# A change to a kernel

A Trainium2 kernel in raw Bass for eight cores. Each change is traced through the code before it is run; then its result is given, and at the end why.

## The inputs

From the reference program:

~~~python
kernel_name = 'mk_flamingo_gated_d2_seqx_r4_c56b54'
~~~

The reference program's inputs, by name, type and shape, before any split over the cores:

~~~text
x: float32 [16, 112, 256]
ctx_768: float32 [16, 375, 192]
mask_BxS2_bk0: bool [16, 375]
g_xattn: float32 [2]
g_ffn: float32 [2]
L0_xattn_ln_x_g: float32 [192]
L0_xattn_ln_x_b: float32 [192]
L0_xattn_ln_l_g: float32 [256]
L0_xattn_ln_l_b: float32 [256]
L0_xattn_qn_g: float32 [64]
L0_xattn_kn_g: float32 [64]
L0_xattn_Wq: float32 [256, 256]
L0_xattn_Wkv: float32 [512, 192]
L0_xattn_Wlkv: float32 [512, 256]
L0_xattn_Wo: float32 [256, 256]
L0_xattn_bo: float32 [256]
L0_ffn_gate_query: float32 [16, 256]
L0_ffn_log_temp: float32 []
L0_ffn_w1: float32 [16, 256, 1024]
L0_ffn_b1: float32 [16, 1024]
L0_ffn_w2: float32 [16, 1024, 256]
L0_ffn_b2: float32 [16, 256]
L1_xattn_Wq: float32 [256, 256]
L1_xattn_bq: float32 [256]
L1_xattn_Wk: float32 [192, 256]
L1_xattn_bk: float32 [256]
L1_xattn_Wv: float32 [192, 256]
L1_xattn_bv: float32 [256]
L1_xattn_Wo: float32 [256, 256]
L1_xattn_bo: float32 [256]
L1_ffn_attn_norm_w: float32 [256]
L1_ffn_ffn_norm_w: float32 [256]
L1_ffn_wq: float32 [256, 256]
L1_ffn_wk: float32 [256, 256]
L1_ffn_wv: float32 [256, 256]
L1_ffn_wo: float32 [256, 256]
L1_ffn_router_w: float32 [256, 8]
L1_ffn_w1: float32 [8, 256, 512]
L1_ffn_w3: float32 [8, 256, 512]
L1_ffn_w2: float32 [8, 512, 256]
L1_ffn_freqs_cis: float32 [512, 16]
~~~

## The kernel

This version passes the check below. Parts that the changes do not touch are left out, as marked.

~~~python
from contextlib import ExitStack
import concourse.bass as bass
from concourse import mybir
F32 = mybir.dt.float32
F16 = mybir.dt.float16
U8 = mybir.dt.uint8
ALU = mybir.AluOpType
ACT = mybir.ActivationFunctionType
AX = mybir.AxisListType
CORES = 8
B_ALL = 16
B = B_ALL // CORES
S, D = 112, 256
C, CD = 375, 192
CT, CP = 3, 125
CF = CD // 2
DC = D // 128
# ... lines 18 to 21 left out
HG = 128 // PAD
E0, F0, CAP = 16, 1024, 64
SINKHORN = 6
# ... lines 25 to 28 left out
HIGH_BY = ["dve" if e >= RING and p == 3 else "act" for e in range(E0) for p in range(PIECES)]
LOW_BY = ["dve" if e >= RING and (p == 3 or (p == 2 and e % 2)) else "pool" for e in range(E0) for p in range(PIECES)]
LOADS = {"xa0": (0, 4), "route": (4, 6), "ex0": (6, E0)}
EARLY = {"xa0": range(0, 12), "route": range(12, RING * PIECES)}
M_STAGED = 2
M_LOADS = {"xa1": (0, 3), "sa": (3, 6), "ex1": (6, E1)}
M_PIECES = {"xa1": range(0, 3), "sa": range(3, 3 * 4), "ex1": range(3 * 4, 3 * E1)}
LN_EPS = 1e-5
RMS_EPS = 1e-6
# ... lines 38 to 46 stand in the diff
    ROWS[_name] = (sum(n for _, n in ROWS.values()), _n)
NCOLS = sum(n for _, n in COLS.values())
NROWS = sum(n for _, n in ROWS.values())
def widen(ap, axis, n):
    ap = ap.unsqueeze(axis)
    shape = list(ap.shape)
    shape[axis] = n
    return ap.broadcast_to(shape)
class Chain:
    def __init__(self, eng, sem, base=0):
        self.eng, self.sem, self.base, self.n = eng, sem, base, 0
    def __call__(self, instruction):
        self.n += 1
        instruction.then_inc(self.sem, 1)
        self.eng.wait_ge(self.sem, self.base + self.n)
class Core:
    def __init__(self, nc, inputs, out):
        self.nc, self.inp, self.out = nc, inputs, out
        self.stack, self.w0_stack, self.xa1_stack = ExitStack(), ExitStack(), ExitStack()
# ... lines 66 to 70 left out
    def col(self, name, c=0, n=1, parts=128):
        at = COLS[name][0] + c
        return self.cols[0:parts, at:at + n]
    def row(self, name, c=0, n=None, parts=S):
        at, width = ROWS[name]
        return self.rows[0:parts, at + c:at + c + (width - c if n is None else n)]
class Stage:
    def __init__(self, core, name):
        self.core, self.nc, self.name, self.stack = core, core.nc, name, ExitStack()
# ... lines 80 to 84 left out
    def sb(self, name, shape, dt=F32):
        return self.stack.enter_context(self.nc.sbuf_tensor(f"{self.name}_{name}", shape, dt))
    def bank(self, name, dt=F32, cols=512):
        return self.stack.enter_context(self.nc.psum_tensor(f"{self.name}_{name}", [128, cols], dt))
    def sem(self, name):
        self.core.spent.append(self.nc.alloc_semaphore(name=f"{self.name}_{name}"))
        return self.core.spent[-1]
def after(eng, sem, value):
    if not (isinstance(value, int) and value <= 0):
        eng.wait_ge(sem, value)
def nth(order, what, b, j=0):
    return [e for e in order if e[0] == what].index((what, b, j)) + 1
XA0_FRONT = [
    ("norm", 0, 0), ("cT", 0, 0), ("cT", 0, 1), ("xT", 0, 0), ("norm", 1, 0), ("kv", 0, 0), ("lat", 0, 0), ("once", 0, 0),
    ("kv", 0, 1), ("kv", 0, 2), ("cT", 1, 0), ("ssc", 0, 0), ("cT", 1, 1), ("xT", 1, 0), ("ssl", 0, 0), ("kv", 1, 0),
# ... lines 100 to 111 left out
XA0_PROJ = [e for e in XA0_ORDER if e[0] in ("xT", "kv", "lat")]
def xa0_at(what, b, j=0):
    return nth(XA0_ORDER, what, b, j)
def l0_xattn_stage(core):
    nc, inp = core.nc, core.inp
    def keep(name, shape, dt=F32):
        return core.stack.enter_context(nc.sbuf_tensor(name, shape, dt))
    core.stored = core.stack.enter_context(nc.semaphore("stored"))
    core.x = keep("x_tokens", [S, B, D])
    core.x_sums = keep("x_sums", [S, B, 6])
    core.ident = keep("ident", [128, 128])
    core.cols = keep("cols", [128, NCOLS])
# ... lines 124 to 130 stand in the diff
    with Stage(core, "xa0") as st:
        ctx = st.sb("ctx", [CP, B, CT, CD])
        csums = st.sb("csums", [CP, B, CT, 6])
        cmom, cve, crstd = st.sb("cmom", [CP, B, CT, 2]), st.sb("cve", [CP, B, CT]), st.sb("crstd", [CP, B, CT])
        xmom, xve, xrstd, xve2 = st.sb("xmom", [S, B, 2]), st.sb("xve", [S, B]), st.sb("xrstd", [S, B]), st.sb("xve2", [S, B])
        wkv_room = st.sb("wkv", [CP, 2, 2 * D])
# ... lines 137 to 145 left out
        cT = st.sb("cT", [CF, B, 2, C])
        xT = st.sb("xT", [128, B, DC, S])
# ... lines 148 to 163 left out
        add = ctx[0:S, 0, :, :].rearrange("p t d -> p (t d)")[:, 0:D]
# ... lines 165 to 170 left out
        (x_in, rows_in, cols_in, ident_in, wkv_in, wl_in, wo_in, mask_in, gate_ready, half_ready, stats, var_ready,
# ... lines 172 to 175 left out
         gates_in) = (st.sem(n) for n in
# ... lines 177 to 181 left out
        ctx_in = [st.sem(f"ctx_in{b}") for b in range(B)]
        core.w_in = [st.sem(f"w_in{n}") for n in range(SLOTS0)]
        core.high = {engine: st.sem(f"high_{engine}") for engine in ("act", "dve")}
        core.low = {engine: st.sem(f"low_{engine}") for engine in ("pool", "dve")}
# ... lines 186 to 189 left out
        def kT_parts(b, j):
            to, of = kT[:, b, 2 * j:2 * j + 2, :], kT_bank(j)
            tiles = CT * (CP + 1)
            return ((to[:, :, 0:C].rearrange("p h (t s) -> p h t s", t=CT),
                     of[:, :, 0:tiles].rearrange("p h (t s) -> p h t s", t=CT)[:, :, :, 0:CP]),
                    (to[:, :, C:KEYS0], of[:, :, tiles:tiles + S]))
        def per_head(a):
            return a.rearrange("p (h d) -> p h d", d=HD0)
        with nc.Block() as block:
            @block.sync
            def _(sp):
                def context(b):
                    sp.dma_start(ctx[:, b, :, :], inp["ctx"][b, :, :].rearrange("(t p) d -> p t d", p=CP))\
                      .then_inc(ctx_in[b], 16)
                context(0)
                sp.dma_start(core.ident[:], inp["ident"]).then_inc(ident_in, 16)
                sp.dma_start(wkv, inp["w0kv"].rearrange("(c p) n -> p c n", p=CF)).then_inc(wkv_in, 16)
                sp.dma_start(wl[:], inp["w0l"].rearrange("(c p) n -> p c n", p=128)).then_inc(wl_in, 16)
                context(1)
                sp.dma_start(masks[:].rearrange("p b c -> p (b c)"), inp["mask"].broadcast_to([S, B * C]))\
# ... lines 210 to 221 stand in the diff
                pool.wait_ge(half_ready, 1)
                def power(out, x, parts, n):
                    pool.tensor_tensor(out, x, core.half[0:parts, 0:n], ALU.pow).then_inc(rstd_ready, 1)
                pool.wait_ge(var_ready, 1)
                power(crstd[:, 0, :], cve[:, 0, :], CP, CT)
                pool.wait_ge(var_ready, 2)
                power(xrstd[:], xve[:], S, B)
                pool.wait_ge(var_ready, 3)
                power(xve2[:], xve2[:], S, B)
                pool.wait_ge(var_ready, 4)
                power(crstd[:, 1, :], cve[:, 1, :], CP, CT)
                for j in EARLY["xa0"]:
                    split_low(core, pool, j)
            @block.vector
            def _(dve):
                def moments(n, out, sums_of, xs):
                    for k, x in enumerate(xs):
# ... lines 239 to 241 left out
                    for k in range(len(xs)):
                        last = dve.bn_aggr(out(k), sums_of(k))
                    last.then_inc(stats, 1)
                    dve.wait_ge(stats, n + 2)
                def context_moments(n, b):
                    dve.wait_ge(ctx_in[b], 16)
# ... lines 248 to 254 stand in the diff
                        dve.tensor_scalar(cn[:, b, t, :], ctx[:, b, t, :], cmom[:, b, t, 0:1], crstd[:, b, t:t + 1],
                                          ALU.subtract, ALU.mult).then_inc(cn_ready, 1)
                context_moments(0, 0)
                dve.wait_ge(x_in, 16)
                moments(2, lambda b: xmom[:, b, :], lambda b: core.x_sums[:, b, :], [core.x[:, b, :] for b in range(B)])
                dve.tensor_scalar(xve[:], xmom[:, :, 1], LN_EPS, None, ALU.add).then_inc(var_ready, 1)
                normalise_context(0)
                dve.wait_ge(rstd_ready, 2)
# ... lines 263 to 266 left out
                dve.tensor_scalar(xve2[:], xve2[:], LN_EPS, None, ALU.add).then_inc(var_ready, 1)
                context_moments(6, 1)
                for what, b, j in XA0_ORDER:
                    if what == "norm":
                        if b == 0:
                            dve.wait_ge(rstd_ready, 3)
# ... lines 273 to 276 left out
                        dve.tensor_scalar(xn[:, b, :], core.x[:, b, :], xmom[:, b, 0:1], xrstd[:, b:b + 1],
                                          ALU.subtract, ALU.mult).then_inc(cn_ready, 1)
                    if what == "once":
# ... lines 280 to 288 left out
                        dve.tensor_scalar(bo[:], core.row("bo0"), core.gate[0:S, 0:1], None, ALU.mult).then_inc(const, 1)
# ... lines 290 to 366 left out
            def _(act):
# ... lines 368 to 374 left out
                highs = iter(EARLY["xa0"])
                act.wait_ge(cols_in, 16)
                for what, b, j in XA0_ORDER:
                    if what == "cT":
                        act.wait_ge(cT_written, at("cT", b, j))
                        act.activation(cT[:, b, j, :], trans[j][0:CF, 0:C], ACT.Identity,
                                       scale=core.col("lnx_g", j, parts=CF),
                                       bias=core.col("lnx_b", j, parts=CF)).then_inc(cT_ready, 1)
                    if what in ("xT", "kv", "lat"):
                        bank = proj[XA0_PROJ.index((what, b, j)) % 2]
                    if what == "xT":
                        act.wait_ge(xT_written, at("xT", b))
                        for c in range(DC):
                            last = act.activation(xT[:, b, c, :], bank[:, c * S:(c + 1) * S], ACT.Identity,
                                                  scale=core.col("lnl_g", c), bias=core.col("lnl_b", c))\
# ... lines 390 to 393 left out
                    if what == "lat":
                        of = (slice(0, 2 * D), slice(2 * D, 3 * D))[j]
# ... lines 396 to 421 left out
                    if what == "sc":
                        i = at("sc", b, j)
                        act.wait_ge(scores_ready, i)
                        act.activation(probs[:, i % 3, :], scores[:, i % 3, :], ACT.Exp, scale=-1.0,
                                       bias=top[:, b, j:j + 1], accum_out=total[:, b, j:j + 1]).then_inc(probs_ready, 1)
# ... lines 427 to 436 left out
            def _(pe):
                idc, ids = core.ident[0:CP, 0:CP], core.ident[0:S, 0:S]
                pe.wait_ge(ident_in, 16)
                for what, b, j in XA0_ORDER:
                    if what in ("xT", "kv", "lat"):
                        use = XA0_PROJ.index((what, b, j))
                        bank = proj[use % 2]
                        for kind, ready in (("xT", xT_ready), ("kv", kv_ready), ("lat", lat_ready)):
                            if use >= 2 and XA0_PROJ[use - 2][0] == kind:
                                of = XA0_PROJ[use - 2]
# ... lines 447 to 468 left out
                    if what == "lat":
# ... lines 470 to 472 left out
                        of = (slice(0, 2 * D), slice(2 * D, 3 * D))[j]
# ... lines 474 to 500 left out
                    if what == "sc":
                        i, of = at("sc", b, j), slice(j * S, (j + 1) * S)
# ... lines 503 to 508 left out
                    if what == "pt":
# ... lines 510 to 518 left out
                        pe.transpose(o[0:S, CT * S:(CT + 1) * S], probs[:, i % 3, C:KEYS0], ids).then_inc(pt_written, 1)
# ... lines 520 to 542 left out
def load_weights(core, sp, first, last):
    for e in range(first, last):
        earlier = [n for n in range(e) if SLOT[n] == SLOT[e]]
# ... lines 546 to 548 left out
        sp.dma_start(staged[:, 0:W0].rearrange("p (c f) -> p c f", f=F0),
                     core.inp["w1"][e, :, :].rearrange("(c p) f -> p c f", p=128)).then_inc(core.w_in[SLOT[e]], 16)
        sp.dma_start(staged[:, W0:2 * W0].rearrange("p (c f) -> p c f", f=D),
                     core.inp["w2"][e, :, :].rearrange("(c p) f -> p c f", p=128)).then_inc(core.w_in[SLOT[e]], 16)
def made_by(engines, engine, j):
    return engines[:j + 1].count(engine)
def wait_split(core, eng, e):
    for engine, low in core.low.items():
        after(eng, low, made_by(LOW_BY, engine, (e + 1) * PIECES - 1))
def split_high(core, eng, j, used=None):
    e, p = divmod(j, PIECES)
    at = slice(p * 2 * W0 // PIECES, (p + 1) * 2 * W0 // PIECES)
    eng.wait_ge(core.w_in[SLOT[e]], 32 * (SLOT[:e + 1].count(SLOT[e])))
    if used is not None:
        after(eng, used, e - RING + 1)
    to, staged = core.w0[:, e % RING, 0, at], core.w_staged[SLOT[e]][:, at]
    made = eng.tensor_copy(to, staged) if HIGH_BY[j] == "dve" else eng.activation(to, staged, ACT.Copy)
    made.then_inc(core.high[HIGH_BY[j]], 1)
def split_low(core, eng, j):
    e, p = divmod(j, PIECES)
    at = slice(p * 2 * W0 // PIECES, (p + 1) * 2 * W0 // PIECES)
    eng.wait_ge(core.high[HIGH_BY[j]], made_by(HIGH_BY, HIGH_BY[j], j))
    eng.tensor_tensor(core.w0[:, e % RING, 1, at], core.w_staged[SLOT[e]][:, at], core.w0[:, e % RING, 0, at],
                      ALU.subtract).then_inc(core.low[LOW_BY[j]], 1)
# ... lines 573 to 584 stand in the diff
MASK_ROOT = 32768.0
class ContextPrep:
    def __init__(self, core, st):
        nc = core.nc
        def keep(name, shape, dt=F32):
            return core.xa1_stack.enter_context(nc.sbuf_tensor(name, shape, dt, side="right"))
        self.core, self.inp = core, core.inp
        core.k1, core.k2 = (keep(n, [128, B, H1 // HG, C], F16) for n in ("k1", "k2"))
        core.v = keep("v", [CP, B, CT, H1, 2 * VW], F16)
        core.xa1_wq, core.xa1_wo = (keep(n, [128, DC, D]) for n in ("xa1_wq", "xa1_wo"))
# ... lines 595 to 597 left out
        self.cT = st.sb("cT", [CF, B, 2, 2, C], F16)
        self.khi, self.klow = (st.sb(n, [128, 3, C], F16) for n in ("khi", "klow"))
        self.banks = [st.bank(f"front{n}") for n in range(FRONT_BANKS)]
        (self.wkv_in, self.ctx_in, self.rest_in, self.whi_ready, self.wlo_ready, self.ones_ready, self.cT_written, self.cT_hi,
         self.cT_lo, self.k_written, self.khi_ready, self.klow_ready, self.k2_ready, self.k1_ready, self.v_written, self.v_hi,
         self.v_lo) = (st.sem(n) for n in
            "wkv_in ctx_in rest_in whi_ready wlo_ready ones_ready cT_written cT_hi cT_lo k_written khi_ready klow_ready "
            "k2_ready k1_ready v_written v_hi v_lo".split())
    def at(self, *event):
        return nth(CTX_EVENTS, *event)
    def bank(self, event):
        return self.banks[CTX_EVENTS.index(event) % FRONT_BANKS]
    def load(self, sp):
        sp.dma_start(self.wkv[:], self.inp["w1kv"].rearrange("(c p) n -> p c n", p=CF)).then_inc(self.wkv_in, 16)
# ... lines 612 to 614 left out
        for dst, src in ((self.core.xa1_wq, "w1q"), (self.core.xa1_wo, "w1o")):
            sp.dma_start(dst[:], self.inp[src].rearrange("(c p) n -> p c n", p=128)).then_inc(self.rest_in, 16)
    def pe(self, pe, event):
        what, b, j = event
        n = CTX_EVENTS.index(event)
        if n >= FRONT_BANKS:
            of = CTX_EVENTS[n - FRONT_BANKS]
            pe.wait_ge({"cT": self.cT_lo, "k": self.k1_ready, "v": self.v_lo}[of[0]], self.at(*of))
        bank, idc = self.bank(event), self.core.ident[0:CP, 0:CP]
        terms = [(c, w, z) for c in range(2) for w, z in ((self.wh, 0), (self.wh, 1), (self.wl, 0))]
        if what == "cT":
            pe.wait_ge(self.ctx_in, 16 * B)
            for t in range(CT):
                last = pe.transpose(bank[0:CF, t * CP:(t + 1) * CP], self.ctx[:, b, t, j * CF:(j + 1) * CF], idc)
            last.then_inc(self.cT_written, 1)
        if what == "k":
            pe.wait_ge(self.cT_lo, self.at("cT", b, 1))
            pe.wait_ge(self.wlo_ready, 1)
            for q, (c, w, z) in enumerate(terms):
                last = pe.matmul(bank[:, 0:C], w[:, c, j * 128:(j + 1) * 128], self.cT[:, b, c, z, :], start=(q == 0),
                                 stop=(q == len(terms) - 1))
            last.then_inc(self.k_written, 1)
        if what == "v":
            for q, (c, w, z) in enumerate(terms):
                last = pe.matmul(bank[0:CP, 0:D], self.cT[:, b, c, z, j * CP:(j + 1) * CP], w[:, c, H1 * PAD:],
                                 start=(q == 0), stop=(q == len(terms) - 1))
            last.then_inc(self.v_written, 1)
    def act(self, act, event):
        what, b, j = event
        n, bank = self.at(*event), self.bank(event)
        if what == "cT":
            act.wait_ge(self.cT_written, n)
            act.activation(self.cT[:, b, j, 0, :], bank[0:CF, 0:C], ACT.Copy).then_inc(self.cT_hi, 1)
        if what == "k":
            act.wait_ge(self.k_written, n)
            after(act, self.k2_ready, n - 3)
            act.activation(self.khi[:, n % 3, :], bank[:, 0:C], ACT.Identity, bias=self.core.col("bk", j))\
               .then_inc(self.khi_ready, 1)
        if what == "v":
            act.wait_ge(self.v_written, n)
            act.activation(self.core.v[:, b, j, :, 0:HD1], bank[0:CP, 0:D].rearrange("p (h d) -> p h d", d=HD1), ACT.Copy)\
               .then_inc(self.v_hi, 1)
    def pool(self, pool, event):
        what, b, j = event
        if what == "k":
            n = self.at(*event)
            second, first, place = (self.core.col("pad_masks", m) for m in range(3))
            pool.wait_ge(self.khi_ready, n)
            after(pool, self.k1_ready, n - 3)
            pool.tensor_scalar(self.klow[:, n % 3, :], self.khi[:, n % 3, :], second, 0.0, ALU.mult, ALU.add)\
                .then_inc(self.klow_ready, 1)
            pool.tensor_scalar(self.core.k2[:, b, j, :], self.khi[:, n % 3, :], first, place, ALU.mult, ALU.add)\
                .then_inc(self.k2_ready, 1)
    def dve(self, dve, event):
        what, b, j = event
        n, bank = self.at(*event), self.bank(event)
        if what == "cT":
            dve.wait_ge(self.cT_hi, n)
            dve.tensor_tensor(self.cT[:, b, j, 1, :], bank[0:CF, 0:C], self.cT[:, b, j, 0, :], ALU.subtract)\
               .then_inc(self.cT_lo, 1)
        if what == "k":
            dve.wait_ge(self.klow_ready, n)
            dve.scalar_tensor_tensor(out=self.core.k1[:, b, j, :], in0=bank[:, 0:C], scalar=self.core.col("bk", j),
                                     in1=self.klow[:, n % 3, :], op0=ALU.add, op1=ALU.subtract).then_inc(self.k1_ready, 1)
        if what == "v":
            dve.wait_ge(self.v_hi, n)
            dve.tensor_tensor(self.core.v[:, b, j, :, VW:VW + HD1], bank[0:CP, 0:D].rearrange("p (h d) -> p h d", d=HD1),
                              self.core.v[:, b, j, :, 0:HD1], ALU.subtract).then_inc(self.v_lo, 1)
# ... lines 683 to 690 stand in the diff
    core.gates = keep("gates", [S, BE])
    core.b1 = keep("b1", [128, E0, F0 // 128])
    core.b2 = keep("b2", [128, E0, D])
    with Stage(core, "route") as st:
        core.biases_in = st.sem("biases_in")
        prep = ContextPrep(core, st)
# ... lines 697 to 709 stand in the diff
        taken = st.sb("taken", [BE, S])
        order = st.sb("order", [BE, S])
# ... lines 712 to 721 stand in the diff
                prep.load(sp)
                sp.dma_start(core.b1[:].rearrange("p e f -> p (e f)"), inp["b1"]).then_inc(core.biases_in, 16)
                sp.dma_start(core.b2[:].rearrange("p e d -> p (e d)"), inp["b2"].broadcast_to([128, E0 * D]))\
                  .then_inc(core.biases_in, 16)
                load_weights(core, sp, *LOADS["route"])
                sp.wait_ge(prep.rest_in, 32)
            @block.gpsimd
            def _(pool):
                pool.wait_ge(var_ready, 1)
                pool.tensor_tensor(rstd[:], ve[:], core.half[0:S, 0:B], ALU.pow).then_inc(rstd_ready, 1)
                pool.memset(core.v[:, :, :, :, HD1:VW], 1.0)
                pool.memset(core.v[:, :, :, :, VW + HD1:2 * VW], 0.0)
# ... lines 734 to 748 stand in the diff
                for b in range(B):
# ... lines 750 to 756 stand in the diff
                    dve.tensor_scalar(xn[:, b, :], core.x[:, b, :], moments[:, b, 0:1], rstd[:, b:b + 1],
                                      ALU.subtract, ALU.mult).then_inc(normed, 1)
                dve.wait_ge(normed, B)
                dve.tensor_copy(core.norm_hi[:], xn[:]).then_inc(hi_ready, 1)
# ... lines 761 to 803 stand in the diff
                dve.tensor_copy(core.place[:], placeb[0:S, 0:BE])
                dve.tensor_scalar(core.gates[:], placeb[0:S, BE:2 * BE], core.gate[0:S, 2:3], None, ALU.mult)
# ... lines 806 to 840 stand in the diff
                ids, idr = core.ident[0:S, 0:S], core.ident[0:BE, 0:BE]
                for b in range(B):
                    pe.wait_ge(normed, b + 1)
                    for c in range(DC):
                        last = pe.transpose(xTb[:, (b * DC + c) * S:(b * DC + c + 1) * S], xn[:, b, c * 128:(c + 1) * 128], ids)
                    last.then_inc(xT_written, 1)
# ... lines 847 to 860 stand in the diff
    FC = F0 // 128
    SLOTS = B * CAP
    HALF_F = FC // 2
    AHEAD = RING - 2
    def pieces_of(e):
        return range(e * PIECES, (e + 1) * PIECES) if RING <= e < E0 else ()
    core.w_staged.append(keep("w0_staged2", [128, 2 * W0]))
    with Stage(core, "ex0") as st:
# ... lines 869 to 872 left out
        xT = st.sb("xT", [128, 2, 2, DC, SLOTS], F16)
# ... lines 874 to 882 left out
        (const, pick_ready, gat_written, xT_ready, gates_written, slot_gate_ready, pickT_written, pickT_ready,
         hid_written, h_ready, hi_ready, lo_ready, y_written, yf_ready, yhi_ready, ylo_ready, sc_written, x_updated) = (st.sem(n) for n in
# ... lines 885 to 887 left out
        with nc.Block() as block:
# ... lines 889 to 897 left out
            def _(dve):
                place = core.place[:].rearrange("p (b e) -> p e b", e=E0)
                for first, last in ((0, 1), (1, E0)):
                    n = last - first
                    dve.tensor_tensor(pick[:, first:last, :, :],
                                      core.row("iota").unsqueeze(1).unsqueeze(1).broadcast_to([S, n, B, CAP]),
                                      widen(place[:, first:last, :], 3, CAP), ALU.is_equal).then_inc(pick_ready, 1)
# ... lines 905 to 907 left out
                dve.tensor_tensor(gates16[:, :, 1:2], gates, gates16[:, :, 0:1], ALU.subtract).then_inc(const, 1)
                def split_hidden(e):
                    for half in range(2):
                        of = slice(half * HALF_F, (half + 1) * HALF_F)
                        dve.wait_ge(h_ready, FC * e + HALF_F * (half + 1))
                        after(dve, y_written, e - 1)
                        dve.tensor_copy(hh[:, e % 2, 0, of, :], h[:, e % 2, of, :]).then_inc(hi_ready, 1)
                        dve.wait_ge(hi_ready, 2 * e + half + 1)
                        dve.tensor_tensor(hh[:, e % 2, 1, of, :], h[:, e % 2, of, :], hh[:, e % 2, 0, of, :],
                                          ALU.subtract).then_inc(lo_ready, 1)
# ... lines 918 to 956 left out
            def _(act):
# ... lines 958 to 964 left out
                for i in range(E0 + 1):
                    highs = [j for j in pieces_of(i + AHEAD) if HIGH_BY[j] == "act"]
# ... lines 967 to 988 left out
            def _(pe):
# ... lines 990 to 1024 left out
                def scatter(e):
# ... lines 1026 to 1028 left out
                    for b in range(B):
                        of = slice(b * CAP, (b + 1) * CAP)
# ... lines 1031 to 1058 left out
def xa1_order():
# ... lines 1060 to 1062 left out
    def of(g, what, n=1, i=0):
        return [(what, groups[g][0], groups[g][1] * n + i)] if 0 <= g < len(groups) else []
    order = [("x", 0, 0), ("x", 1, 0), ("q", 0, 0), ("q1T", 0, 0)] + of(0, "max", HG, 0) + of(0, "max", HG, 1)
# ... lines 1066 to 1079 left out
def l1_xattn_stage(core, keep):
    nc, inp = core.nc, core.inp
    NC = H1 // HG
    W = HG * S
    wq, wo, k1, k2, v = core.xa1_wq, core.xa1_wo, core.k1, core.k2, core.v
    core.s_wqk, core.s_wv = keep("s_wqk", [128, DC, 2 * D]), keep("s_wv", [128, DC, D])
    core.s_wo, core.router = keep("s_wo", [128, DC, D]), keep("router", [128, DC, E1])
    core.freqs = keep("freqs", [S, HD1])
    core.q1, core.q2 = (keep(n, [S, B, NC, HG * DIAGONAL], F16) for n in ("q1", "q2"))
    q1, q2 = core.q1, core.q2
    core.s_kk, core.s_v = keep("s_kk", [S, B, 2, H1 * PAD], F16), keep("s_v", [S, B, H1, 2 * VW], F16)
    core.causal_heads, core.ident_scaled = keep("causal_heads", [S, W], F16), keep("ident_scaled", [S, W], F16)
    with Stage(core, "xa1") as st:
# ... lines 1093 to 1095 left out
        xT = st.sb("xT", [128, B, DC, S])
# ... lines 1097 to 1102 left out
        both = st.sb("both", [S, B, H1, HD1])
        heads = st.sb("heads", [S, B, D])
        headsT = st.sb("headsT", [128, B, DC, S])
        add = st.sb("add", [S, B, D])
# ... lines 1107 to 1138 left out
        with nc.Block() as block:
# ... lines 1140 to 1148 left out
            def _(pool):
# ... lines 1150 to 1164 left out
                lows = iter(M_PIECES["xa1"])
# ... lines 1166 to 1249 left out
            def _(act):
                act.preload_act_table_set("natural_log_exp_and_others")
                highs = iter(M_PIECES["xa1"])
# ... lines 1253 to 1278 left out
            def _(pe):
                ids, idh = core.ident[0:S, 0:S], core.identh[0:S, 0:S]
                for what, b, j in XA1_ORDER:
# ... lines 1282 to 1317 left out
                    if what == "pv":
# ... lines 1319 to 1323 left out
                        of = [(t, p) for t in range(CT) for p in (ph, pl)]
# ... lines 1325 to 1355 left out
def sa_order():
# ... lines 1357 to 1360 left out
    def of(g, what):
        return [(what, *groups[g])] if 0 <= g < len(groups) else []
    order = [(what, b, 0) for what in ("norm", "x") for b in range(B)]
# ... lines 1364 to 1381 left out
def l1_self_attn_stage(core, keep):
    nc = core.nc
    NC = H1 // HG
    W = HG * S
    core.base = keep("base", [S, B, D])
    core.hT = keep("hT", [128, 2, DC, B * S], F16)
    core.logits = keep("logits", [S, B, E1])
    wqk, wv, wo, router, freqs = core.s_wqk, core.s_wv, core.s_wo, core.router, core.freqs
    q1, q2, kk, v = core.q1, core.q2, core.s_kk, core.s_v
    with Stage(core, "sa") as st:
# ... lines 1392 to 1394 left out
        xT = st.sb("xT", [128, B, DC, S])
# ... lines 1396 to 1402 left out
        both = st.sb("both", [S, B, H1, HD1])
# ... lines 1404 to 1431 left out
        with nc.Block() as block:
# ... lines 1433 to 1436 left out
            def _(pool):
# ... lines 1438 to 1441 left out
                lows = M_PIECES["sa"]
# ... lines 1443 to 1448 left out
            def _(dve):
# ... lines 1450 to 1467 left out
                for what, b, j in SA_ORDER:
# ... lines 1469 to 1506 left out
                    if what == "max":
                        dve.wait_ge(max_written, at("max", b, j))
                        dve.tensor_reduce(diagonal(q2, b)[:, j * HG:(j + 1) * HG, HD1],
                                          bank_of("max", b, j)[0:S, 0:W].rearrange("p (i s) -> p i s", i=HG), AX.X, ALU.max,
                                          negate=True).then_inc(m_ready, 1)
# ... lines 1512 to 1554 left out
            def _(act):
                highs = iter(M_PIECES["sa"])
                for what, b, j in SA_ORDER:
                    if what == "x":
                        act.wait_ge(xT_written, at("x", b))
                        for c in range(DC):
                            act.activation(xT[:, b, c, :], bank_of("x", b)[:, c * S:(c + 1) * S], ACT.Copy,
                                           scale=core.col("attn_w", c)).then_inc(xT_ready, 1)
# ... lines 1563 to 1596 left out
                    if what == "hn":
                        act.wait_ge(hn_written, at("hn", b))
                        for c in range(DC):
                            act.activation(hTf[:, b, c, :], bank_of("hn", b)[:, c * S:(c + 1) * S], ACT.Copy,
                                           scale=core.col("ffn_w", c)).then_inc(hTf_ready, 1)
# ... lines 1602 to 1604 left out
            def _(pe):
                ids, idh = core.ident[0:S, 0:S], core.identh[0:S, 0:S]
# ... lines 1607 to 1616 left out
                for what, b, j in SA_ORDER:
                    if what in ("norm", "turn", "halves", "high", "low", "out"):
                        continue
                    bank, order = bank_of(what, b, j), taking[sa_banks(what, b)]
# ... lines 1621 to 1692 left out
def experts1_stage(core, keep):
    nc = core.nc
    FC = F1 // 128
    W = B * S
    place_mixture(core, keep, E1)
    with Stage(core, "ex1") as st:
# ... lines 1699 to 1703 left out
        split = st.sb("split", [128, 2, 2, FC, W], F16)
# ... lines 1705 to 1711 left out
        with nc.Block() as block:
# ... lines 1713 to 1724 left out
            def _(dve):
                step = Chain(dve, dve_step)
                def best(n):
# ... lines 1728 to 1784 left out
            def _(act):
# ... lines 1786 to 1796 left out
                highs = iter(M_PIECES["ex1"])
# ... lines 1798 to 1837 left out
def build(nc, inputs, out):
    core = Core(nc, inputs, out)
    with core.stack:
        with core.w0_stack:
            l0_xattn_stage(core)
            with ExitStack() as kept:
                def keep(name, shape, dt=F32):
                    return kept.enter_context(nc.sbuf_tensor(name, shape, dt))
# ... lines 1846 to 1848 left out
        with ExitStack() as kept:
            def keep(name, shape, dt=F32):
                return kept.enter_context(nc.sbuf_tensor(name, shape, dt))
            def signal(name):
                return kept.enter_context(nc.semaphore(name))
# ... lines 1854 to 1864 left out
def kernel(**inputs):
    import numpy as _np
# ... lines 1867 to 1869 left out
    def take(name):
        return _np.asarray(inputs[name])
    def column(a, parts):
        out = _np.zeros((128, a.size // parts), _np.float32)
        out[:parts] = a.reshape(-1, parts).T
        return out
    def doubled(a):
        heads = a.reshape(*a.shape[:-1], H1, 1, HD1)
        return _np.repeat(heads, 2, -2).reshape(*a.shape[:-1], H1 * PAD)
    places = _np.arange(128) % PAD
    cols = {
        "lnx_g": column(take("L0_xattn_ln_x_g"), CF), "lnx_b": column(take("L0_xattn_ln_x_b"), CF),
        "lnl_g": column(take("L0_xattn_ln_l_g"), 128), "lnl_b": column(take("L0_xattn_ln_l_b"), 128),
# ... lines 1883 to 1888 stand in the diff
        "bo0": take("L0_xattn_bo"), "bo1": take("L1_xattn_bo"), "bv1": take("L1_xattn_bv"), "bq1": take("L1_xattn_bq"),
        "iota": _np.arange(CAP, dtype=_np.float32), "qn_g": take("L0_xattn_qn_g"), "kn_g": take("L0_xattn_kn_g"),
    }
    wlkv = take("L0_xattn_Wlkv")
    arrays = {
# ... lines 1894 to 1896 left out
        "ident": _np.eye(128, dtype=_np.float32),
        "cols": _np.concatenate([cols[n] for n in COLS], 1),
        "rows": _np.concatenate([rows[n] for n in ROWS])[None, :],
        "w0kv": take("L0_xattn_Wkv").T,
        "w0l": _np.concatenate([wlkv[:D], take("L0_xattn_Wq"), wlkv[D:]]).T,
        "w0o": take("L0_xattn_Wo").T,
    }
    arrays.update(more_arrays(take, doubled, _np))
    arrays = {f"in_{n}": _np.ascontiguousarray(a) for n, a in arrays.items()}
    per_core = []
    for core in range(CORES):
        own = slice(core * B, (core + 1) * B)
        mine = dict(arrays)
        mine["in_x"] = _np.ascontiguousarray(arrays["in_x"][own])
        mine["in_ctx"] = _np.ascontiguousarray(arrays["in_ctx"][own])
        mine["in_mask"] = _np.ascontiguousarray(arrays["in_mask"][own].reshape(1, B * C))
# ... lines 1913 to 1932 left out
~~~

## The check

Each version is built for the chip and then run in the instruction-level simulator with its race detector on. The run must end, and the outputs must be finite and agree with the reference within bounds. A version can fail by a data race, a semaphore race, a deadlock, NaN or inf, wrong values, a read of memory that it has not written, or a refusal by the build. The simulator fills memory that was never written with NaN and refuses most reads of bytes that still belong to an earlier tile.

## Change 1, to the kernel above

~~~diff
--- before.py
+++ after.py
@@ -38,9 +38,10 @@
 RMS_MIN_SQ = 1e-16
 NEG = -1e9
 MASKED = 1e30
+FAR = 2.0 ** 100
 COLS, ROWS = {}, {}
 for _name, _n in (("lnx_g", 2), ("lnx_b", 2), ("lnl_g", 2), ("lnl_b", 2),
-                  ("bk", 4), ("pad_masks", 3), ("attn_w", 2), ("ffn_w", 2)):
+                  ("bk", 4), ("pad_masks", 3), ("attn_w", 2), ("ffn_w", 2), ("others", B)):
     COLS[_name] = (sum(n for _, n in COLS.values()), _n)
 for _name, _n in (("g_xattn", 2), ("g_ffn", 2), ("log_temp", 1), ("bo0", D), ("bo1", D), ("bv1", D), ("bq1", D),
                   ("iota", CAP), ("qn_g", HD0), ("kn_g", HD0)):
@@ -124,7 +125,7 @@
     core.rows = keep("rows", [128, NROWS])
     core.half = keep("minus_half", [128, 64])
     core.identh = keep("ident_half", [128, 128], F16)
-    core.gate_query = keep("gate_query", [128, DC, B, B * E0])
+    core.gate_query = keep("gate_query", [128, DC, E0])
     core.gate = keep("gate_tanh", [128, 4])
     core.w_staged = [core.w0_stack.enter_context(nc.sbuf_tensor(f"w0_staged{n}", [128, 2 * W0], F32)) for n in range(2)]
     core.w0 = core.w0_stack.enter_context(nc.sbuf_tensor("w0_split", [128, RING, 2, 2 * W0], F16))
@@ -210,12 +211,10 @@
                   .then_inc(mask_in, 16)
                 sp.dma_start(core.rows[:, 4:NROWS], inp["rows"][:, 4:NROWS].broadcast_to([128, NROWS - 4])).then_inc(rows_in, 16)
                 sp.dma_start(wo[:], inp["w0o"].rearrange("(c p) n -> p c n", p=128)).then_inc(wo_in, 16)
-                sp.wait_ge(zeroed, 2)
-                for b in range(B):
-                    sp.dma_start(core.gate_query[:, :, b, b * E0:(b + 1) * E0],
-                                 inp["gate_query"].rearrange("(c p) n -> p c n", p=128)).then_inc(gate_query_in, 16)
+                sp.dma_start(core.gate_query[:], inp["gate_query"].rearrange("(c p) n -> p c n", p=128))\
+                  .then_inc(gate_query_in, 16)
                 load_weights(core, sp, *LOADS["xa0"])
-                sp.wait_ge(gate_query_in, 16 * B)
+                sp.wait_ge(gate_query_in, 16)
             @block.gpsimd
             def _(pool):
                 pool.memset(core.half[:], -0.5).then_inc(half_ready, 1)
@@ -248,7 +247,6 @@
                     moments(n, lambda t: cmom[:, b, t, :], lambda t: csums[:, b, t, :], [ctx[:, b, t, :] for t in range(CT)])
                     dve.tensor_scalar(cve[:, b, :], cmom[:, b, :, 1], LN_EPS, None, ALU.add).then_inc(var_ready, 1)
                 dve.memset(ptb[0][:], 0.0).then_inc(zeroed, 1)
-                dve.memset(core.gate_query[:], 0.0).then_inc(zeroed, 1)
                 def normalise_context(b):
                     dve.wait_ge(rstd_ready, 1 if b == 0 else 4)
                     for t in range(CT):
@@ -573,12 +571,14 @@
 CTX_EVENTS = [("cT", b, c) for b in range(B) for c in range(2)]
 for _b in range(B):
     CTX_EVENTS += [("k", _b, c) for c in range(H1 // HG)] + [("v", _b, t) for t in range(CT)]
-ACT_PAUSE = {n + 1: event for n, event in enumerate(CTX_EVENTS) if n + 1 < 3 * SINKHORN}
-DVE_PAUSE = {n + (2 if event[0] == "cT" else 3): event for n, event in ACT_PAUSE.items()}
-ACT_LAST = CTX_EVENTS[len(ACT_PAUSE):]
-DVE_LEFT = [event for n, event in DVE_PAUSE.items() if n >= 3 * SINKHORN] + ACT_LAST
-DVE_BEFORE_TOP = [event for event in DVE_LEFT if event[0] == "v"][:1]
-DVE_LAST = [event for event in DVE_LEFT if event not in DVE_BEFORE_TOP]
+CTX_WITH_FIRST = [event for event in CTX_EVENTS if event[0] == "cT"]
+CTX_BEHIND = {2: ("k", 0, 0), 3: ("k", 0, 1), 4: ("k", 0, 2), 5: ("k", 0, 3)}
+CTX_LATE = [event for event in CTX_EVENTS if event not in CTX_WITH_FIRST and event not in CTX_BEHIND.values()]
+DVE_AFTER_V = {1: ("cT", 0, 0), 2: ("cT", 1, 0)}
+DVE_AFTER_U = {1: ("cT", 0, 1), 2: ("cT", 1, 1), 4: ("k", 0, 0), 5: ("k", 0, 1)}
+DVE_LEFT = [event for event in CTX_EVENTS if event not in DVE_AFTER_V.values() and event not in DVE_AFTER_U.values()]
+DVE_AFTER_TOP = {2 * n: event for n, event in enumerate(DVE_LEFT[:4])}
+DVE_LAST = DVE_LEFT[4:]
 FRONT_BANKS = 5
 VW = HD1 + 1
 DIAGONAL = 128 + PAD
@@ -683,8 +683,6 @@
 def routing_stage(core, keep):
     nc, inp = core.nc, core.inp
     BE = B * E0
-    BLK = 32
-    PADDED = 4 * BLK
     core.norm_hi = keep("norm_hi", [S, B, D], F16)
     core.norm_lo = keep("norm_lo", [S, B, D], F16)
     core.place = keep("place", [S, BE])
@@ -697,13 +695,13 @@
         moments, ve, rstd = st.sb("moments", [S, B, 2]), st.sb("ve", [S, B]), st.sb("rstd", [S, B])
         xn = st.sb("xn", [S, B, D])
         xT = st.sb("xT", [128, B, DC * S])
-        invt = st.sb("invt", [BE, 1])
-        rows = st.sb("rows", [BE, PADDED])
-        by_expert = st.sb("by_expert", [BLK, PADDED])
-        e = st.sb("e", [BLK, PADDED])
-        m, s, ln = (st.sb(n, [BLK, PADDED // E0]) for n in ("m", "s", "ln"))
-        v = st.sb("v", [BE, S])
-        um, us, ul = (st.sb(n, [BE, 1]) for n in ("um", "us", "ul"))
+        invt = st.sb("invt", [S, 1])
+        m, s, ln = (st.sb(n, [S, B]) for n in ("m", "s", "ln"))
+        d, e, t = (st.sb(n, [S, BE]) for n in ("d", "e", "t"))
+        um, us, u1 = (st.sb(n, [BE, 1]) for n in ("um", "us", "u1"))
+        kernelT, kernel = st.sb("kernelT", [BE, S]), st.sb("kernel", [S, BE])
+        first_u, u, v = st.sb("first_u", [BE, B]), st.sb("u", [BE, B]), st.sb("v", [S, B])
+        scaled = st.sb("scaled", [S, BE])
         aff = st.sb("aff", [BE, S])
         left = st.sb("left", [BE, S])
         best = st.sb("best", [BE, 8])
@@ -712,10 +710,17 @@
         ones = st.sb("ones", [BE, S])
         logits = st.bank("logits")
         xTb, placeb = st.bank("xTb"), st.bank("placeb")
-        (dve_step, normed, hi_ready, xT_written, xT_ready, logits_written, t_ready, u_ready,
-         e_ready, s_ready, l_ready, v_ready, ul_ready, aff_ready, place_written, tscale, var_ready, rstd_ready) = (
-            st.sem(n) for n in "dve_step normed hi_ready xT_written xT_ready logits_written t_ready u_ready "
-            "e_ready s_ready l_ready v_ready ul_ready aff_ready place_written tscale var_ready rstd_ready".split())
+        tTb, affTb, upb = xTb[0:BE, 0:S], xTb[0:BE, S:2 * S], xTb[0:BE, 2 * S:2 * S + B]
+        vpb, kernelb = logits[0:S, BE:BE + B], placeb[0:S, 2 * BE:3 * BE]
+        others = core.col("others", 0, B, parts=BE)
+        (dve_step, normed, hi_ready, xT_written, xT_ready, logits_written, d_ready, e_ready, s_ready, l_ready, t_ready,
+         tT_written, um_ready, kernelT_ready, kernel_written, kernel_ready, u_ready, v_ready, vp_written, up_written,
+         scaled_ready, affT_written, order_ready, place_written, tscale, var_ready, rstd_ready) = (
+            st.sem(n) for n in "dve_step normed hi_ready xT_written xT_ready logits_written d_ready e_ready s_ready l_ready "
+            "t_ready tT_written um_ready kernelT_ready kernel_written kernel_ready u_ready v_ready vp_written up_written "
+            "scaled_ready affT_written order_ready place_written tscale var_ready rstd_ready".split())
+        def by_batch(a):
+            return a.rearrange("p (b e) -> p b e", e=E0)
         with nc.Block() as block:
             @block.sync
             def _(sp):
@@ -734,15 +739,10 @@
                 pool.wait_ge(prep.whi_ready, 1)
                 pool.tensor_tensor(prep.wl[:], prep.wkv[:], prep.wh[:], ALU.subtract).then_inc(prep.wlo_ready, 1)
                 lows = iter(EARLY["route"])
-                for i in range(SINKHORN):
-                    for n in range(3):
-                        if 3 * i + n in ACT_PAUSE:
-                            prep.pool(pool, ACT_PAUSE[3 * i + n])
-                    split_low(core, pool, next(lows))
-                for event in ACT_LAST:
+                for event in CTX_EVENTS:
                     prep.pool(pool, event)
-                for j in lows:
-                    split_low(core, pool, j)
+                    if event[0] == "k":
+                        split_low(core, pool, next(lows))
             @block.vector
             def _(dve):
                 step = Chain(dve, dve_step)
@@ -750,7 +750,6 @@
                     last = dve.bn_aggr(moments[:, b, :], core.x_sums[:, b, :])
                 step(last)
                 dve.tensor_scalar(ve[:], moments[:, :, 1], LN_EPS, None, ALU.add).then_inc(var_ready, 1)
-                dve.memset(rows[:], 0.0)
                 dve.memset(ones[:], 1.0)
                 dve.wait_ge(rstd_ready, 1)
                 for b in range(B):
@@ -761,43 +760,48 @@
                 dve.wait_ge(hi_ready, 1)
                 dve.tensor_tensor(core.norm_lo[:], xn[:], core.norm_hi[:], ALU.subtract)
                 dve.wait_ge(logits_written, 1)
-                dve.wait_ge(tscale, 1)
-                step(dve.tensor_scalar(rows[:, 0:S], logits[0:BE, 0:S], invt[:], None, ALU.mult))
-                def pause(n):
-                    if n in DVE_PAUSE:
-                        prep.dve(dve, DVE_PAUSE[n])
-                by3 = by_expert[:].rearrange("p (k e) -> p k e", e=E0)
-                for i in range(SINKHORN):
-                    step(dve.transpose(by_expert[:], rows[:]))
-                    step(dve.tensor_reduce(m[:], by3, AX.X, ALU.max))
-                    dve.tensor_tensor(by3, by3, widen(m[:], 2, E0), ALU.subtract).then_inc(t_ready, 1)
-                    pause(3 * i)
-                    dve.wait_ge(e_ready, i + 1)
-                    dve.tensor_reduce(s[:], e[:].rearrange("p (k e) -> p k e", e=E0), AX.X, ALU.add).then_inc(s_ready, 1)
-                    pause(3 * i + 1)
-                    dve.wait_ge(l_ready, i + 1)
-                    step(dve.tensor_tensor(by3, by3, widen(ln[:], 2, E0), ALU.subtract))
-                    step(dve.transpose(rows[:], by_expert[:]))
-                    dve.tensor_reduce(um[:], rows[:, 0:S], AX.X, ALU.max, negate=True).then_inc(u_ready, 1)
-                    pause(3 * i + 2)
-                    dve.wait_ge(ul_ready, i + 1)
-                    last = dve.tensor_scalar(rows[:, 0:S], rows[:, 0:S], um[:], ul[:], ALU.add, ALU.subtract)
-                    if i < SINKHORN - 1:
-                        step(last)
-                    else:
-                        last.then_inc(u_ready, 1)
-                for event in DVE_BEFORE_TOP:
-                    prep.dve(dve, event)
-                dve.wait_ge(aff_ready, 1)
-                step(dve.tensor_copy(left[:], aff[:]))
+                first = by_batch(logits[0:S, 0:BE])
+                step(dve.tensor_reduce(m[:], first, AX.X, ALU.max))
+                dve.tensor_tensor(by_batch(d[:]), first, widen(m[:], 2, E0), ALU.subtract).then_inc(d_ready, 1)
+                dve.wait_ge(e_ready, 1)
+                dve.tensor_reduce(s[:], by_batch(e[:]), AX.X, ALU.add).then_inc(s_ready, 1)
+                dve.wait_ge(l_ready, 1)
+                dve.scalar_tensor_tensor(out=by_batch(t[:]), in0=by_batch(d[:]), scalar=invt[:], in1=widen(ln[:], 2, E0),
+                                         op0=ALU.mult, op1=ALU.subtract).then_inc(t_ready, 1)
+                dve.wait_ge(tT_written, 1)
+                dve.tensor_reduce(um[:], tTb, AX.X, ALU.max, negate=True).then_inc(um_ready, 1)
+                dve.wait_ge(kernelT_ready, 1)
+                step(dve.tensor_scalar(first_u[:], others, us[:], None, ALU.add))
+                dve.reciprocal(u[:], first_u[:]).then_inc(u_ready, 1)
+                for i in range(1, SINKHORN):
+                    dve.wait_ge(vp_written, i)
+                    dve.reciprocal(v[:], vpb).then_inc(v_ready, 1)
+                    if i in DVE_AFTER_V:
+                        prep.dve(dve, DVE_AFTER_V[i])
+                    if i == SINKHORN - 1:
+                        dve.wait_ge(v_ready, i)
+                        dve.wait_ge(kernel_ready, 1)
+                        dve.tensor_tensor(by_batch(scaled[:]), by_batch(kernel[:]), widen(v[:], 2, E0), ALU.mult)\
+                           .then_inc(scaled_ready, 1)
+                    dve.wait_ge(up_written, i)
+                    dve.reciprocal(u[:], upb).then_inc(u_ready, 1)
+                    if i in DVE_AFTER_U:
+                        prep.dve(dve, DVE_AFTER_U[i])
+                dve.wait_ge(u_ready, SINKHORN)
+                step(dve.tensor_reduce(u1[:], u[:], AX.X, ALU.add))
+                dve.wait_ge(affT_written, 1)
+                step(dve.tensor_scalar(aff[:], affTb, u1[:], None, ALU.mult))
                 for r in range(CAP // 8):
-                    step(dve.max(best[:], left[:]))
-                    step(dve.match_replace(left[:], best[:], left[:], -1.0))
+                    of = left if r else aff
+                    step(dve.max(best[:], of[:]))
+                    step(dve.match_replace(left[:], best[:], of[:], -1.0))
+                    if r in DVE_AFTER_TOP:
+                        prep.dve(dve, DVE_AFTER_TOP[r])
                 step(dve.tensor_scalar(taken[:], left[:], 0.0, None, ALU.is_lt))
                 step(dve.tensor_tensor_scan(order[:], ones[:], taken[:], 0.0, ALU.mult, ALU.add))
                 step(dve.tensor_tensor(order[:], order[:], taken[:], ALU.mult))
-                dve.tensor_scalar(order[:], order[:], -1.0, None, ALU.add).then_inc(aff_ready, 1)
-                dve.tensor_tensor(taken[:], aff[:], taken[:], ALU.mult).then_inc(aff_ready, 1)
+                dve.tensor_scalar(order[:], order[:], -1.0, None, ALU.add).then_inc(order_ready, 1)
+                dve.tensor_tensor(taken[:], aff[:], taken[:], ALU.mult).then_inc(order_ready, 1)
                 for event in DVE_LAST:
                     prep.dve(dve, event)
                 dve.wait_ge(place_written, 2)
@@ -806,35 +810,26 @@
             @block.scalar
             def _(act):
                 act.preload_act_table_set("natural_log_exp_and_others")
-                act.activation(invt[:], core.row("log_temp", parts=BE), ACT.Exp, scale=-1.0).then_inc(tscale, 1)
+                act.activation(invt[:], core.row("log_temp"), ACT.Exp, scale=-1.0).then_inc(tscale, 1)
                 for b in range(B):
                     act.wait_ge(xT_written, B)
                     act.activation(xT[:, b, :], xTb[:, b * DC * S:(b + 1) * DC * S], ACT.Copy).then_inc(xT_ready, 1)
+                act.wait_ge(tscale, 1)
+                act.wait_ge(d_ready, 1)
+                act.activation(e[:], d[:], ACT.Exp, scale=invt[:]).then_inc(e_ready, 1)
+                act.wait_ge(s_ready, 1)
+                act.activation(ln[:], s[:], ACT.Ln).then_inc(l_ready, 1)
+                act.wait_ge(um_ready, 1)
+                act.activation(kernelT[:], tTb, ACT.Exp, bias=um[:], accum_out=us[:]).then_inc(kernelT_ready, 1)
+                act.wait_ge(kernel_written, 1)
+                act.activation(kernel[:], kernelb, ACT.Copy).then_inc(kernel_ready, 1)
                 act.wait_ge(prep.wkv_in, 16)
                 act.activation(prep.wh[:], prep.wkv[:], ACT.Copy).then_inc(prep.whi_ready, 1)
                 highs = iter(EARLY["route"])
-                for i in range(SINKHORN):
-                    act.wait_ge(t_ready, i + 1)
-                    act.activation(e[:], by_expert[:], ACT.Exp).then_inc(e_ready, 1)
-                    act.wait_ge(s_ready, i + 1)
-                    act.activation(ln[:], s[:], ACT.Ln).then_inc(l_ready, 1)
-                    for n in (3 * i, 3 * i + 1):
-                        if n in ACT_PAUSE:
-                            prep.act(act, ACT_PAUSE[n])
-                    act.wait_ge(u_ready, i + 1)
-                    act.activation(v[:], rows[:, 0:S], ACT.Exp, bias=um[:], accum_out=us[:]).then_inc(v_ready, 1)
-                    act.wait_ge(v_ready, i + 1)
-                    act.activation(ul[:], us[:], ACT.Ln).then_inc(ul_ready, 1)
-                    if 3 * i + 2 in ACT_PAUSE:
-                        prep.act(act, ACT_PAUSE[3 * i + 2])
-                    if i < SINKHORN - 1:
+                for event in CTX_EVENTS:
+                    prep.act(act, event)
+                    if event[0] == "k":
                         split_high(core, act, next(highs))
-                act.wait_ge(u_ready, SINKHORN + 1)
-                act.activation(aff[:], rows[:, 0:S], ACT.Exp).then_inc(aff_ready, 1)
-                for event in ACT_LAST:
-                    prep.act(act, event)
-                for j in highs:
-                    split_high(core, act, j)
                 act.preload_act_table_set("gelu_apprx_tanh_and_others")
             @block.tensor
             def _(pe):
@@ -847,14 +842,32 @@
                 for b in range(B):
                     pe.wait_ge(xT_ready, b + 1)
                     for c in range(DC):
-                        last = pe.matmul(logits[0:BE, 0:S], core.gate_query[:, c, b, :], xT[:, b, c * S:(c + 1) * S],
-                                         start=(b == 0 and c == 0), stop=(b == B - 1 and c == DC - 1))
+                        last = pe.matmul(logits[0:S, b * E0:(b + 1) * E0], xT[:, b, c * S:(c + 1) * S], core.gate_query[:, c, :],
+                                         start=(c == 0), stop=(c == DC - 1))
                 last.then_inc(logits_written, 1)
-                for event in CTX_EVENTS:
+                for event in CTX_WITH_FIRST:
                     prep.pe(pe, event)
-                pe.wait_ge(aff_ready, 2)
+                pe.wait_ge(t_ready, 1)
+                pe.transpose(tTb, t[:], ids).then_inc(tT_written, 1)
+                pe.wait_ge(kernelT_ready, 1)
+                pe.transpose(kernelb, kernelT[:], idr).then_inc(kernel_written, 1)
+                for i in range(1, SINKHORN):
+                    pe.wait_ge(u_ready, i)
+                    pe.matmul(vpb, kernelT[:], u[:], start=True, stop=True).then_inc(vp_written, 1)
+                    pe.matmul(upb, idr, others, start=True, stop=False)
+                    pe.wait_ge(kernel_ready, 1)
+                    pe.wait_ge(v_ready, i)
+                    pe.matmul(upb, kernel[:], v[:], start=False, stop=True).then_inc(up_written, 1)
+                    if i == SINKHORN - 1:
+                        pe.wait_ge(scaled_ready, 1)
+                        pe.transpose(affTb, scaled[:], ids).then_inc(affT_written, 1)
+                    if i in CTX_BEHIND:
+                        prep.pe(pe, CTX_BEHIND[i])
+                for event in CTX_LATE:
+                    prep.pe(pe, event)
+                pe.wait_ge(order_ready, 1)
                 pe.transpose(placeb[0:S, 0:BE], order[:], idr).then_inc(place_written, 1)
-                pe.wait_ge(aff_ready, 3)
+                pe.wait_ge(order_ready, 2)
                 pe.transpose(placeb[0:S, BE:2 * BE], taken[:], idr).then_inc(place_written, 1)
 def experts0_stage(core, keep):
     nc = core.nc
@@ -1883,6 +1896,7 @@
         "bk": column(doubled(take("L1_xattn_bk")), 128),
         "pad_masks": _np.stack([places >= HD1, places < HD1, places == HD1], 1).astype(_np.float32),
         "attn_w": column(take("L1_ffn_attn_norm_w"), 128), "ffn_w": column(take("L1_ffn_ffn_norm_w"), 128),
+        "others": _np.stack([_np.where(_np.arange(128) // E0 == b, 0.0, FAR) for b in range(B)], 1).astype(_np.float32),
     }
     rows = {
         "g_xattn": take("g_xattn"), "g_ffn": take("g_ffn"), "log_temp": take("L0_ffn_log_temp").reshape(1),
~~~

### Trace

**1. The hunks.**
- `FAR`, and a two-wide column `others` in `COLS`.
- `gate_query` becomes `[128, DC, E0]`, with one DMA in place of B. Its memset and the second `zeroed` increment go; the wait becomes 16.
- `CTX_*` and `DVE_*` tables replace the `PAUSE` tables.
- Routing buffers: `rows`, `by_expert` and `ul` go; `d, e, t, kernelT, kernel, u, v, scaled, u1` come. PSUM views: `tTb, affTb, upb` in bank `xTb`, `vpb` in `logits`, `kernelb` in `placeb`.
- Pool, DVE, ACT and PE streams are rewritten, with new semaphores.
- The host adds `others`.

**2. Setup.** B=2, E0=16, BE=32, S=112, DC=2. The DMA `inp["gate_query"].rearrange("(c p) n -> p c n", p=128)` gives `[128,2,16]`, exactly the new buffer. All bytes are written, so the memset is not needed. The ptb memset still gives `zeroed` 1. `others` enters through `core.cols`, which the host builds over all `COLS`. The column load itself is left out; ACT's `act.wait_ge(cols_in, 16)` waits for it in xa0. `gate_query` shrinks and the new tiles are small. PSUM stays at five front banks plus three.

**3. Are the logits shaped legally, and do their groups clear each other?** `xT[:, b, c*S:(c+1)*S]` is [128,112] and `gate_query[:, c, :]` is [128,16], giving [112,16] at columns 0:16 and 16:32. For b=0 the c=0 and c=1 matmuls finish before b=1 starts. The Trainium skill's PSUM page says a start clears bits, not data, so b=0 keeps its sums. DVE's `d` takes one PSUM tensor and one SBUF tensor, which is legal.

**4. First normalisation.** `step` holds `m` before `d` is formed. ACT waits `tscale` 1 and `d_ready` 1 before `e`. `l_ready` reaches DVE after that, so `invt`, `d` and `ln` are all ordered before `t`. PE waited `xT_ready` 2 before the logits, so ACT has finished reading xTb when `pe.transpose(tTb, t[:], ids)` writes it. DVE reads tTb first, and ACT only after `um_ready`, so those two readers do not meet in the bank. `us` and `kernelT` are complete at `kernelT_ready`.

**5. Loop values.** `vpb`: `kernelT` [32,112] with `u` [32,2] gives [112,2]. `upb`: `idr` with `others`, then `kernel` [112,32] with `v` [112,2], gives [32,2]. An off-batch entry is about 2^100, its reciprocal about 2^-100, so it vanishes beside the real u. The first expert normalisation is inside `ln`, and i=1..5 add five more. u has its first value plus five, six in all. `u1` sums the two columns and `aff` is K·v·u. The -max shift cancels in u. No zero divisor appears from the printed algebra with ordinary logits.

**6. Accumulation and buffer reuse, i=1.** DVE gives `u_ready` 1; PE writes vpb and starts upb. No other write enters xTb before the `start=False` matmul, so the partial sum survives. `up_written` 1 releases DVE's read of upb, then `u_ready` becomes 2. At i=2 PE waits `u_ready` 2 before vpb and before the next upb start. DVE's read and PE's rewrite are therefore ordered. u is rewritten only after `up_written` i, behind both matmuls. v is rewritten after `vp_written` i+1, which in-order PE completion places behind the last use. i=3 and i=4 repeat this.

**7. Does the context work deadlock?** Events are 0–3 cT, 4–7 k of batch 0, 8–10 v, 11–14 k, 15–17 v. cT uses banks 0–3 without a reuse wait. DVE completes cT in order: (0,0), (0,1), (1,0), (1,1) over i=1 and i=2. PE's k(0,0) at i=2 needs `cT_lo` 2, given after u at i=1. DVE's k(0,0) at i=4 needs `klow_ready` 1, whose k matmul PE issued at i=2. k(0,1) at i=5 has its matmul at i=3. Later, event 11 needs event 6, DVE's r=0 work; event 12 needs r=2; 13 needs r=4; 14 needs r=6; 15 needs v(0,2) in `DVE_LAST`. DVE does not await `place_written` until after `DVE_LAST`. No cycle is visible.

**8. Do all early split pieces run?** Eight k events call `next(highs)` and `next(lows)` eight times. `EARLY["route"]` is `range(12, RING * PIECES)` and `RING` is left out. The old six unconditional `next(lows)` calls need at least six pieces; with four pieces per expert RING=5 gives exactly eight. A larger RING would leave pieces unsplit, but that line is not printed and carries no finding.

**9. Last trip, i=5: is the new transpose ordered against DVE's read of upb?** PE runs:
`pe.matmul(upb, kernel[:], v[:], start=False, stop=True).then_inc(up_written, 1)`
then `pe.wait_ge(scaled_ready, 1)` and `pe.transpose(affTb, scaled[:], ids)`.
DVE runs `v` → `v_ready` 5, `scaled` → `scaled_ready` 1, then `dve.wait_ge(up_written, i)` with i=5, then `dve.reciprocal(u[:], upb)`.
`scaled_ready` is raised before DVE reads upb, so it does not cover that read. `up_written` 5 releases DVE, while PE needs nothing further from it to begin the transpose. `u_ready` 6 follows the read, but PE waits only for `u_ready` 5 in this trip.
upb is `xTb[0:32, 224:226]` and affTb is `xTb[0:32, 112:224]`: different columns, but the same bank and the same quadrant 0. The PSUM page says a TensorE write and a VectorE read on one bank and quadrant collide even at disjoint columns, and the hardware does not arbitrate. This pair is unordered, and both become ready at about the same moment.

**10. Could an earlier wait close step 9?** The `kernel_ready` and `v_ready` waits precede the up matmul. `CTX_BEHIND[5]` comes after the transpose. Nothing printed lies between that uses `u_ready` 6. The question stays open as a fault.

**11. Remaining places.** `aff` waits `affT_written`. `u1` waits `u_ready` 6 and is held by `step`. At r=0 `match_replace` writes all of `left` from `aff`, so no unwritten read follows. The two placeb transposes wait `order_ready` 1 and 2; ACT's read of kernelb is behind PE's earlier `kernel_ready` wait.

**12. Weighing.** The algebra, the slots and the context schedule close on the printed lines. The one fault found is PE's affTb transpose against DVE's reciprocal of upb in bank xTb at i=5, with no semaphore between them. It is expected to be reported as a PSUM bank conflict. Doubt remains over the unprinted RING and over whether disjoint columns are flagged.

Verdict before the run: it fails with a data race (chance of passing: 23 in 100).

### Result

The version failed with a data race.

~~~text
PsumBankConflict: PSUM bank conflict (core 0): PE WRITE(route_xTb) and the earlier DVE READ(route_xTb) both use PSUM bank 6, partitions 0-31, and nothing orders them: the earlier instruction is DVE instruction #130 and engine PE is only synchronized with DVE instructions through #129.
Prior Instruction I-849 : DVE Reciprocal wait:S[route_up_written]>=5 out=[dt.float32@route_u_set:[[2, 32], [1, 2]]] in=[dt.float32@route_xTb_set+224:[[512, 32], [1, 2]]]  update:S[route_u_ready]++1
Current Instruction I-1093 :  PE Matmult wait:S[route_scaled_ready]>=1 out=[dt.float32@route_xTb_set+112:[[512, 32], [1, 112]]] in=[dt.float32@ident_set:[[128, 112], [1, 112]], dt.float32@route_scaled_set:[[32, 112], [1, 32]]] start_tensor_calc=True stop_tensor_calc=True is_transpose=True tile_size=(128, 32) tile_position=(0, 0)  update:S[route_affT_written]++1
~~~

## Trying a fix

Step 9 found this fault: DVE #130 (I-849) is the reciprocal of upb waiting for `up_written` 5, and I-1093 is the affTb transpose, held only by `scaled_ready` 1. Both touch bank 6, partitions 0-31. PE must wait for `u_ready` 6, which that reciprocal raises.

~~~diff
--- before.py
+++ after.py
@@ -861,4 +861,5 @@
                     if i == SINKHORN - 1:
                         pe.wait_ge(scaled_ready, 1)
+                        pe.wait_ge(u_ready, SINKHORN)
                         pe.transpose(affTb, scaled[:], ids).then_inc(affT_written, 1)
                     if i in CTX_BEHIND:
~~~

`u_ready` 6 is raised by the last read of upb, so the transpose starts after it. That read needs only `up_written` 5, which PE issues earlier, so no cycle arises. The other printed uses of the three routing banks are ordered by their own semaphores. What remains is a fault hidden behind this one: values with the 2^100 terms, or the unprinted `RING` and its eight split pieces. Neither gives a concrete sign of failure. Chance of passing: 87 in 100.

The patched version passed the check.

The run confirms the patch, and no second fault showed; the patched version was not run on a chip. The patch cures the fault: PE now starts the `affTb` transpose only once the last `upb` read is done. `CTX_BEHIND[5]`, which follows the transpose on PE, now also comes after that reciprocal. Forming `scaled` after that reciprocal on DVE, so that `scaled_ready` covers the read, is another place to mend.

## Why change 1 failed

The rule is the PSUM page's of the Trainium skill: a TensorE write and a VectorE read must be ordered by a semaphore unless they use different banks or different quadrants; different addresses are not enough. Before the change, `xTb` held only the token transposes, and no later PE write followed ACT's copies out of it. A chip would be harmed where the two overlap in time: the page measures error 1004 and wrong reads for such a pair.

The trace in hindsight. The forecast was right, and step 9 decided it, naming the very pair of the message. One detail is false: step 1 lists `e` and `v` among the buffers that come, but both names were there before and only change shape (`v` from `[BE, S]` to `[S, B]`), and it omits the new `first_u`; nothing later rests on this. Step 2 left the column load to unprinted lines, and step 8 rested on the unprinted `RING` and guessed four pieces per expert; it drew no finding. The result settles step 12's doubt whether disjoint columns are flagged: they are. The patched version passed without touching the split calls or the order of the context work, so steps 7 and 8 hide no fault that the check catches. The trace named no second fault.

To carry over. When several PSUM views are packed into one bank, check that semaphores order each TensorE write against every read or write by another engine of any view in that bank and quadrant, whichever comes first. A semaphore that the reading engine raised before its read does not cover it.
